# A change to a kernel

A Trainium2 kernel in raw Bass. Each change is traced through the code before it is run; then its result is given, and at the end why.

## The inputs

From the reference program:

~~~python
kernel_name = 'mk_adj_ffn_d1_adj_256_29fe9d'
_drawn_inputs = setup_inputs
def setup_inputs(seed: int = 0):
    np.random.seed(seed)
    _w = jnp.asarray
    def _rec_inputs():
        import jax
        import jax.numpy as jnp
        _gk = jax.random.key(seed)
        x = -0.0005207 + 1.001 * jax.random.normal(jax.random.fold_in(_gk, 1), (8192, 256), jnp.float32)
        _a = jax.random.bernoulli(jax.random.fold_in(_gk, 2), 0.000488281, (8192, 8192))
        adj = _a.astype(jnp.int32)
        return x, adj
    x, adj = _rec_inputs()
    def _L0_gnn_setup():
        import jax, jax.numpy as jnp
        import numpy as np
        ALPHA = 0.2
        MASK_VAL = -9000000000000000.0
        key = jax.random.key(seed)
        k1, k2, k3, k4 = jax.random.split(key, 4)
        N, Fin, Fout = (8192, 256, 256)
        h = jax.random.normal(k1, (N, Fin), dtype=jnp.float32)
        adj = jax.random.randint(k2, (N, N), 0, 2, dtype=jnp.int32)
        W = jax.random.normal(k3, (Fin, Fout), dtype=jnp.float32) * 0.06
        a = jax.random.normal(k4, (2 * Fout, 1), dtype=jnp.float32) * 0.06
        return {'h': h, 'adj': adj, 'W': W, 'a': a}
    _L0_gnn_all = _L0_gnn_setup()
    _L0_gnn_in = {k: v for k, v in _L0_gnn_all.items() if k in ('W', 'a', )}
    del _L0_gnn_all
    def _L0_ffn_setup():
        import jax, jax.numpy as jnp
        import numpy as np
        B, K, D = (512, 16, 256)
        E = 32
        H = int(D * 0.25)
        key = jax.random.key(seed)
        ks = jax.random.split(key, 7)
        d_rs = D ** (-0.5)
        h_rs = H ** (-0.5)
        x = jax.random.normal(ks[0], (B, K, D), dtype=jnp.float32)
        router_w = jax.random.uniform(ks[1], (E, D), jnp.float32, -d_rs, d_rs)
        router_b = jax.random.uniform(ks[2], (E,), jnp.float32, -d_rs, d_rs)
        W1 = jax.random.uniform(ks[3], (E, D, H), jnp.float32, -h_rs, h_rs)
        b1 = jax.random.uniform(ks[4], (E, H), jnp.float32, -h_rs, h_rs)
        W2 = jax.random.uniform(ks[5], (E, H, D), jnp.float32, -d_rs, d_rs)
        b2 = jax.random.uniform(ks[6], (E, D), jnp.float32, -d_rs, d_rs)
        return {'x': x, 'router_w': router_w, 'router_b': router_b, 'W1': W1, 'b1': b1, 'W2': W2, 'b2': b2}
    _L0_ffn_all = _L0_ffn_setup()
    _L0_ffn_in = {k: v for k, v in _L0_ffn_all.items() if k in ('router_w', 'router_b', 'W1', 'b1', 'W2', 'b2', )}
    del _L0_ffn_all
    return {
        "x": x,
        "adj": adj,
        "L0_gnn_W": _L0_gnn_in["W"],
        "L0_gnn_a": _L0_gnn_in["a"],
        "L0_ffn_router_w": _L0_ffn_in["router_w"],
        "L0_ffn_router_b": _L0_ffn_in["router_b"],
        "L0_ffn_W1": _L0_ffn_in["W1"],
        "L0_ffn_b1": _L0_ffn_in["b1"],
        "L0_ffn_W2": _L0_ffn_in["W2"],
        "L0_ffn_b2": _L0_ffn_in["b2"],
    }
def setup_inputs(seed=0):
    import zlib
    import numpy as np
    out = dict(_drawn_inputs(seed))
    spreads = {}
    factors = {'L0_ffn_b1': 6.415}
    for name, (base, spread) in spreads.items():
        noise = np.random.default_rng([zlib.crc32(name.encode()), seed]).standard_normal(out[name].shape)
        drawn = base * np.exp(spread * noise) if base else spread * noise
        out[name] = jnp.asarray(drawn.astype(out[name].dtype))
    for name, factor in factors.items():
        out[name] = (out[name] * factor).astype(out[name].dtype)
    return out
~~~

## The kernel

This version passes the check below. Parts that the changes do not touch are left out, as marked.

~~~python
import concourse.bass as bass
from concourse import mybir
from collections import namedtuple
from contextlib import ExitStack
P = 128
D = 256
DH = D // P
E = 32
H = 64
ROW = 260
Q = 4
TOP = 8
K = 16
KD = 5
# ... lines 15 to 21 stand in the diff
MASK_VAL = -9000000000000000.0
NO_TOKEN = 1.0e6
Does = namedtuple("Does", "ahead search attend fetch prepare load post place")
def gat_moe(nc, x, adj, gW, ga, rw, rb, W1, b1, W2, b2, out, table, region):
    f32, i32, u32 = mybir.dt.float32, mybir.dt.int32, mybir.dt.uint32
    bf16, f8 = mybir.dt.bfloat16, mybir.dt.float8e4
    ALU, ACT, AX = mybir.AluOpType, mybir.ActivationFunctionType, mybir.AxisListType
    N = x.shape[0]
# ... lines 30 to 37 stand in the diff
    assert RING % 2 == 0 and 2 * GROUP >= GROUP + GATHERS and BLOCKS // RING <= E and LAG % 2 == 0 and NS % (2 * GROUP) == 0 and NS >= LAG + 4 and 3 * RING <= BLOCKS <= P
    ctx = ExitStack()
    with ctx:
        def sb(name, shape, dt=f32):
            return ctx.enter_context(nc.sbuf_tensor(name, shape, dt))
        def ps(name, shape, dt=f32):
            return ctx.enter_context(nc.psum_tensor(name, shape, dt))
        def sem(name):
            return ctx.enter_context(nc.semaphore(name))
        ident = sb("ident", [P, P])
# ... lines 48 to 55 stand in the diff
        first_block = sb("first_block", [P, E])
        pad_shift = sb("pad_shift", [P, E])
        token_no = sb("token_no", [P, NS])
# ... lines 59 to 66 stand in the diff
        w_aug = sb("w_aug", [P, DH, D + 2])
        w_raw = sb("w_raw", [P, DH, D])
        w_t = sb("w_t", [P, DH, D])
# ... lines 70 to 76 stand in the diff
        w1_flat = w1_sb[:, :, :, :].rearrange("p e h n -> p (e h n)")
        xg = [w1_flat[:, i * GROUP * D:(i + 1) * GROUP * D].rearrange("p (r d) -> p r d", r=GROUP) for i in range(2)]
        st = sb("st", [P, GROUP, 6])
        mv = sb("mv", [P, GROUP, 2])
# ... lines 81 to 87 left out
        s1 = sb("s1", [P, NS])
# ... lines 89 to 104 stand in the diff
        slot_col = [sb(f"slot_col{i}", [P, KT]) for i in range(2)]
        slot_key = sb("slot_key", [P, 1])
        slot_pick = sb("slot_pick", [P, KT])
        slot_s = sb("slot_s", [P, KT])
# ... lines 109 to 112 left out
        most_tail = sb("most_tail", [1, 1])
# ... lines 114 to 136 left out
        xT2 = sb("xT2", [P, DH, P])
        lg = sb("lg", [P, E])
# ... lines 139 to 141 left out
        oh = sb("oh", [P, E], bf16)
        count = sb("count", [P, E])
        c2 = sb("c2", [P, E])
# ... lines 145 to 170 left out
        w2_b = [sb(f"w2_b{i}", [P, D]) for i in range(2)]
# ... lines 172 to 185 stand in the diff
        consts = sem("consts")
        v_const = sem("v_const")
        pe_w = sem("pe_w")
        v_w = sem("v_w")
# ... lines 190 to 200 left out
        mean_out = sem("mean_out")
# ... lines 202 to 208 stand in the diff
        pe_ends = sem("pe_ends")
        v_ends = sem("v_ends")
        v_to_slot = sem("v_to_slot")
        pe_slot = sem("pe_slot")
        v_slot = sem("v_slot")
# ... lines 214 to 225 left out
        v_place = sem("v_place")
# ... lines 227 to 230 left out
        pe_lg = sem("pe_lg")
        pe_cum = sem("pe_cum")
        xr_in = [sem(f"xr_in{i}") for i in range(2)]
        sc_out = [sem(f"sc_out{i}") for i in range(2)]
        v_flag = sem("v_flag")
        pe_flag = sem("pe_flag")
# ... lines 237 to 254 left out
        v_y = sem("v_y")
# ... lines 256 to 265 stand in the diff
                    step(i * 2 + par, par, i, i * 2 + par > 0, i * 2 + par + 1 < LAG)
            pair(0)
            if LAG > 4:
                with eng.Fori(1, LAG // 2 - 1) as i:
# ... lines 270 to 294 left out
        DV_A = 7
# ... lines 296 to 421 left out
        def _(pool):
# ... lines 423 to 425 left out
            pool.memset(minus_half[:, :], -0.5).then_inc(consts, 1)
            pool.wait_ge(consts, 4)
            pool.nop(nofuse=True)
            pool.affine_select(out=ident[:, :], in_=ident[:, :], compare_op=ALU.not_equal, fill=1.0, base=0,
# ... lines 430 to 438 stand in the diff
            pool.iota(row_code[:, :], [[1, P]], base=1, channel_multiplier=0,
                      allow_small_or_imprecise_dtypes=True).then_inc(consts, 1)
            pool.iota(tail_no[:, :], [[1, KT]], base=0, channel_multiplier=0,
                      allow_small_or_imprecise_dtypes=True).then_inc(consts, 1)
# ... lines 443 to 449 stand in the diff
            for tile, at, step_odd in ((region_base, 0, SPAN - 1), (direction, 1, -2),
                                       (first_block, 0, SPAN - P), (pad_shift, 0, 1 - P)):
                by_pair = SPAN if tile in (region_base, first_block) else 0
                pool.iota(tile[:, :], [[by_pair, E // 2], [step_odd, 2]], base=at, channel_multiplier=0,
                          allow_small_or_imprecise_dtypes=True).then_inc(consts, 1)
            pool.iota(token_no[:, :], [[P, NS]], base=0, channel_multiplier=1,
# ... lines 456 to 462 stand in the diff
                               pad_row[0:1, 0:ROW // 2]).then_inc(tab_out[par], 16)
# ... lines 464 to 558 left out
        def _(act):
            with nc.allow_non_contiguous_dma(reason="two small vectors"):
# ... lines 561 to 572 stand in the diff
                act.nop(nofuse=True)
                for h in range(DH):
                    act.activation(xT[r % 2][:, h, :], psXn[r % 2][:, h * P:(h + 1) * P], ACT.Copy,
# ... lines 576 to 584 stand in the diff
                    transposes(g * GROUP + r, r)
                    if r % 2 == 0:
                        signs(g, par, r // 2)
# ... lines 588 to 595 left out
            def transposes2(w):
                act.wait_ge(pe_t2, w + 1)
                act.wait_ge(pe_lg, w + 1)
                act.activation(xT2[:, :, :].rearrange("p h n -> p (h n)"), psT[:, 0:D], ACT.Copy).then_inc(a_x2, 1)
            def softmax_exp(u):
                act.wait_ge(v_sm, u * VS + VS)
                act.activation(pr[:, :], ee[:, :], ACT.Exp, bias=nmx[:, 0:1], accum_out=den[:, 0:1]).then_inc(a_p, 1)
            def count_tail(u, par):
                act.wait_ge(pe_slot, u + 1)
                act.wait_ge(v_dec, u * VD + VD)
                act.activation(tail_sign[par][:, :], keys[:, bass.ds(u, 1), KD:K].rearrange("p o k -> p (o k)"), ACT.Sign,
# ... lines 607 to 616 stand in the diff
                if do.post:
                    attention_sum(u - 2, par)
                if do.ahead:
                    signs(u + LAG + 1, 1 - par, 0)
# ... lines 621 to 665 left out
        @block.vector
# ... lines 667 to 678 stand in the diff
            v.memset(pen[:, :], 0.0)
            v.memset(mean_sb[:, :], 0.0)
            for par in range(2):
                v.memset(x1[par][:, :], 0.0)
                v.memset(hT[par][:, :], 1.0)
# ... lines 684 to 691 stand in the diff
            for h in range(DH):
                v.tensor_copy(w_aug[:, h, 0:D], w_raw[:, h, :]).then_inc(v_w, 1)
            for h in range(DH):
# ... lines 695 to 745 stand in the diff
                    v.wait_ge(xg_in[par], i * 16 + 16)
# ... lines 747 to 762 left out
            def table_rows(g, par, i, r):
# ... lines 764 to 766 left out
                v.tensor_copy(table_rows_sb[par][:, r, 0:D + 2], psW[r % 2][:, 0:D + 2]).then_inc(v_wh, 1)
            def prepare(g, par, i, behind, ahead):
                next_i = i if par == 0 else i + 1
# ... lines 770 to 800 stand in the diff
            for r in range(GROUP):
                group_stats(0, 0, 0, r)
# ... lines 803 to 809 stand in the diff
            v.wait_ge(v_w, 3 * DH + 2)
            v.tensor_scalar(xmean[:, :], xmean[:, :], 1.0 / N, None, ALU.mult).then_inc(v_w, 1)
            decode_first(LAG - 1)
            decode_rest(LAG - 1)
# ... lines 814 to 818 left out
            def indices(u, par):
                v.wait_ge(v_dec, u * VD + VD)
                v.tensor_scalar(idx[par][:, 0:KD], keys[:, bass.ds(u, 1), 0:KD].rearrange("p o k -> p (o k)"), -1.0, float(N),
# ... lines 822 to 828 stand in the diff
                if not isinstance(u, int) or u >= 2:
                    v.wait_ge(pe_slot_p, u - 1)
                v.scalar_tensor_tensor(out=to_slot[par][:, :], in0=slot_no[:, :], scalar=tail_row[par][:, KT + 1:KT + 2],
                                       in1=begun[:, :], op0=ALU.is_lt, op1=ALU.mult).then_inc(v_to_slot, 1)
            def rows_of_slots(u, par):
                at = u * VT
                v.wait_ge(pe_slot, u + 3)
                v.tensor_copy(slot_row[par][:, :], psW[0][:, 0:KT + 3]).then_inc(v_slot, 1)
                v.wait_ge(v_slot, at + 1)
                v.scalar_tensor_tensor(out=slot_col[par][:, :], in0=tail_no[:, :], scalar=slot_row[par][:, KT:KT + 1],
                                       in1=part_no[:, 0:1].to_broadcast([P, KT]), op0=ALU.add, op1=ALU.is_equal).then_inc(v_slot, 1)
                v.tensor_scalar(to_row[par][:, :], row_code[:, :], slot_row[par][:, KT + 2:KT + 3], None,
                                ALU.is_equal).then_inc(v_slot, 1)
                v.wait_ge(v_slot, at + 2)
                v.tensor_tensor_reduce(out=slot_pick[:, :], in0=slot_row[par][:, 0:KT], in1=slot_col[par][:, :], scale=1.0,
                                       scalar=0.0, op0=ALU.mult, op1=ALU.add, accum_out=slot_key[:, :]).then_inc(v_slot, 1)
                v.wait_ge(v_slot, at + 4)
                v.tensor_scalar(idx[par][:, KD:KD + 1], slot_key[:, :], -1.0, float(N), ALU.mult, ALU.add).then_inc(v_tail_idx, 1)
# ... lines 847 to 873 left out
            def slot_weights(u, par):
                v.wait_ge(pe_slot_p, u + 1)
                v.tensor_tensor_reduce(out=slot_pick[:, :], in0=psW[1][:, 0:KT], in1=slot_col[par][:, :], scale=1.0,
                                       scalar=0.0, op0=ALU.mult, op1=ALU.add, accum_out=slot_p[:, :]).then_inc(v_diag, 1)
                v.wait_ge(v_diag, 3 * u + 2)
                v.tensor_scalar(diag[:, KD, :], to_row[par][:, :], slot_p[:, 0:1], None, ALU.mult).then_inc(v_diag, 1)
# ... lines 880 to 899 left out
            def post_variance(w, par, strip):
                v.wait_ge(v_post, w * VP + 2 * VP + 5)
                v.tensor_scalar(ve2[:, :], x1[par][:, D + 1:D + 2], EPS, None, ALU.add).then_inc(v_post, 1)
                v.tensor_copy(x1[par][:, D + 2:D + 3], token_no[:, bass.ds(strip, 1)]).then_inc(v_post, 1)
            def post_norm(w, par):
                v.wait_ge(pl_rs2, w + 1)
                v.tensor_scalar(xn2[:, :], x1[par][:, 0:D], x1[par][:, D:D + 1], x1[par][:, D + 1:D + 2],
# ... lines 907 to 913 stand in the diff
                v.max(lmax[:, :], lg[:, :]).then_inc(v_place, 1)
            def place_argmax(w):
                v.wait_ge(v_place, w * VE + VE + 2)
                v.nop(nofuse=True)
                v.max_index(lidx[:, :], lmax[:, :], lg[:, :]).then_inc(v_place, 1)
            def place_expert(w):
                v.wait_ge(v_place, w * VE + VE + 3)
                v.tensor_copy(ef[:, :], lidx[:, 0:1]).then_inc(v_place, 1)
            def place_one_hot(w):
                v.wait_ge(v_place, w * VE + VE + 4)
                v.scalar_tensor_tensor(out=oh[:, :], in0=expert_no[:, :], scalar=ef[:, 0:1], in1=direction[:, :],
# ... lines 925 to 932 stand in the diff
                                       op0=ALU.mult, op1=ALU.add, accum_out=posf[:, :]).then_inc(v_place, 1)
            def place_position(w, par):
# ... lines 935 to 944 stand in the diff
# ... lines 945 to 961 left out
            def step(u, par, do):
# ... lines 963 to 968 left out
                if do.place:
# ... lines 970 to 980 stand in the diff
# ... lines 981 to 983 left out
# ... lines 984 to 1031 stand in the diff
            rounds(v, step)
            v.tensor_reduce(mx[:, :], keys[:, :, K - 1], AX.X, ALU.max).then_inc(v_flag, 1)
            v.tensor_reduce(nmx[:, :], most_words[:, :], AX.X, ALU.max).then_inc(v_flag, 1)
            v.wait_ge(v_flag, 2)
# ... lines 1036 to 1042 stand in the diff
            v.wait_ge(v_flag, 6)
            flag = v.value_load(flag_i[0:1, 0:1], min_val=0, max_val=4 * P)
            with v.If(flag > 0):
# ... lines 1046 to 1048 left out
                def dense(t, par):
                    A = t * DV_STRIP + 1
# ... lines 1051 to 1151 left out
        def _(pe):
            pe.sem_inc(pe_xT, 2)
            pe.sem_inc(pe_wh, 2)
# ... lines 1155 to 1162 stand in the diff
                    pe.wait_ge(v_w, fh)
                    pe.nop(nofuse=True)
                for kh in range(DH):
                    mm = pe.transpose(psT[:, kh * P:(kh + 1) * P], w_raw[:, kh, fh * P:(fh + 1) * P], ident[:, :])
# ... lines 1167 to 1169 left out
            for kh in range(DH):
                for fh in range(DH):
                    mm = pe.matmul(psL[:, 2 * kh:2 * kh + 2], w_t[:, fh, kh * P:(kh + 1) * P], a_sb[:, fh, :],
# ... lines 1173 to 1179 stand in the diff
                pe.wait_ge(v_xn, s + 1 + 2 * GROUP)
                pe.wait_ge(a_xT, 2 * s + 2)
                pe.nop(nofuse=True)
                for h in range(DH):
                    mm = pe.transpose(psXn[r % 2][:, h * P:(h + 1) * P], xn[r % 2][:, h * P:(h + 1) * P], ident[:, :])
                mm.then_inc(pe_xT, 1)
            def table_rows(s, r):
# ... lines 1187 to 1189 left out
                for h in range(DH):
# ... lines 1191 to 1202 stand in the diff
            pe.nop(nofuse=True)
            for h in range(DH):
                mm = pe.matmul(psW[0][0:1, 0:D + 2], xmean[:, h:h + 1], w_aug[:, h, :],
                               start=(h == 0), stop=(h == DH - 1))
            mm.then_inc(pe_w, 1)
            pe.wait_ge(v_wh, NS + 3)
# ... lines 1209 to 1223 stand in the diff
            def tail_scores(u, par):
                pe.wait_ge(v_slot_s, u + 1)
                if not isinstance(u, int) or u:
# ... lines 1227 to 1241 left out
            def post_transposes(w):
# ... lines 1243 to 1245 left out
                for h in range(DH):
# ... lines 1247 to 1287 stand in the diff
                def dense(t, par):
# ... lines 1289 to 1311 left out
            def block_hidden(b, r, turn):
                pe.wait_ge(a_xb, b + 1)
                for h in range(DH):
                    mm = pe.matmul(psH[r % 2][:, 0:P], w1_b[r % 2][:, h, :], xTb[r % 2][:, h, :],
                                   start=(h == 0), stop=(h == DH - 1))
                mm.then_inc(pe_h, 1)
            def block_output(b, r, turn):
                pe.wait_ge(a_hT, b + 1)
                if isinstance(b, int) and b + 2 >= BLOCKS:
                    pe.wait_ge(v_w2, b + 1)
                    pe.nop(nofuse=True)
# ... lines 1323 to 1333 stand in the diff
    import numpy as np
    import concourse.bacc as bacc
    from concourse.bass_utils import run_bass_kernel_spmd as run
# ... lines 1337 to 1342 left out
    N = arrays["in_x"].shape[0]
# ... lines 1344 to 1348 left out
~~~

## The check

Each version is built for the chip and then run in the instruction-level simulator with its race detector on. The run must end, and the outputs must be finite and agree with the reference within bounds. A version can fail by a data race, a semaphore race, a deadlock, NaN or inf, wrong values, a read of memory that it has not written, or a refusal by the build. The simulator fills memory that was never written with NaN and refuses most reads of bytes that still belong to an earlier tile.

## Change 1, to the kernel above

~~~diff
--- before.py
+++ after.py
@@ -15,7 +15,7 @@
 KT = K - KD
 GATHERS = KD + 1
 RING = 6
-KEPT = 4
+FOLD = 8
 GROUP = 8
 EPS = 1e-5
 ALPHA = 0.2
@@ -30,8 +30,10 @@
     NS = N // P
     LAG = NS // GROUP
     C = N // Q
-    WORDS = C // KEPT
-    CAND = Q * TOP * KEPT
+    WORDS = C // FOLD
+    CAND = K * FOLD
+    UNIT = 4096
+    NONE_WORD = 1.75 - 2 ** FOLD
     SPAN = N + 2 * P
     BLOCKS = NS + E - 1
     NULL_ROW = E // 2 * SPAN
@@ -48,8 +50,11 @@
         ones_f = sb("ones_f", [P, P])
         ones_b = sb("ones_b", [P, P], bf16)
         before = sb("before", [P, P], bf16)
-        byte_sign = sb("byte_sign", [P, Q * TOP, KEPT], i32)
-        code_base = sb("code_base", [P, Q, TOP, KEPT])
+        fold_w = sb("fold_w", [P, FOLD, P], f8)
+        word_no = sb("word_no", [P, Q, WORDS], bf16)
+        share = sb("share", [P, P], bf16)
+        fields = sb("fields", [P, K, FOLD + 1], i32)
+        code_base = sb("code_base", [P, K, FOLD])
         expert_no = sb("expert_no", [P, E])
         region_base = sb("region_base", [P, E])
         direction = sb("direction", [P, E])
@@ -59,8 +64,7 @@
         slot_no = sb("slot_no", [P, P])
         row_code = sb("row_code", [P, P])
         tail_no = sb("tail_no", [P, KT])
-        before_f = sb("before_f", [P, P])
-        upto_f = sb("upto_f", [P, P])
+        upto = sb("upto", [P, P], bf16)
         minus_half = sb("minus_half", [P, GROUP])
         part_no = sb("part_no", [P, 1])
         pad_row = sb("pad_row", [P, ROW])
@@ -70,7 +74,7 @@
         a_sb = sb("a_sb", [P, DH, 2])
         rw_sb = sb("rw_sb", [E, D])
         rw_t = sb("rw_t", [P, DH, E])
-        rb_sb = sb("rb_sb", [1, E])
+        rb_sb = sb("rb_sb", [P, E])
         w1_sb = sb("w1_sb", [P, E, DH, H])
         b1_t = sb("b1_t", [H, E])
         w2_sb = sb("w2_sb", [H + 1, E, D])
@@ -89,16 +93,18 @@
         s2 = sb("s2", [P, NS])
         raw_all = sb("raw_all", [P, Q * C], i32)
         raw = [raw_all[:, q * C:(q + 1) * C] for q in range(Q)]
-        sg = [[sb(f"sg{i}{q}", [P, C], f8) for q in range(Q)] for i in range(2)]
+        sg = [sb(f"sg{i}", [P, Q, C], f8) for i in range(2)]
         top_word = sb("top_word", [P, Q, TOP])
-        top_pos = sb("top_pos", [P, Q, TOP], u32)
-        bits = sb("bits", [P, Q * TOP, KEPT], i32)
+        rest_word = sb("rest_word", [P, Q * TOP])
+        word16 = sb("word16", [P, K])
+        word_i = sb("word_i", [P, K], i32)
+        bits = sb("bits", [P, K, FOLD + 1], i32)
         code = sb("code", [P, CAND])
         key = sb("key", [P, CAND])
         key2 = sb("key2", [P, CAND])
         key16 = sb("key16", [P, K])
         keys = sb("keys", [P, NS, K])
-        tails = sb("tails", [P, NS])
+        tails = sb("tails", [P, NS], bf16)
         tail_sign = [sb(f"tail_sign{i}", [P, KT]) for i in range(2)]
         tail_row = [sb(f"tail_row{i}", [P, KT + 3]) for i in range(2)]
         slot_row = [sb(f"slot_row{i}", [P, KT + 3]) for i in range(2)]
@@ -172,14 +178,14 @@
         hT = [sb(f"hT{i}", [P, P]) for i in range(2)]
         yb = [sb(f"yb{i}", [P, D]) for i in range(2)]
         tok = [sb(f"tok{i}", [P, 1], u32) for i in range(2)]
-        psP = ps("psP", [P, 512])
+        psF = [ps(f"psF{i}", [P, 512]) for i in range(2)]
         psW = [ps(f"psW{i}", [P, 512]) for i in range(2)]
         psO = [ps(f"psO{i}", [P, 512]) for i in range(2)]
         psT = ps("psT", [P, 512])
         psL = ps("psL", [P, 512])
-        psC = ps("psC", [P, 512])
-        psXn = [psP, psO[0]]
-        psX = [psP, psW[0]]
+        psC = psL
+        psXn = [psT, psO[0]]
+        psX = [psF[0], psW[0]]
         psH = [psL, psW[1]]
         const_in = sem("const_in")
         ffn_in = sem("ffn_in")
@@ -202,7 +208,8 @@
         raw_in = [sem(f"raw_in{q}") for q in range(Q)]
         a_sg = sem("a_sg")
         v_top = sem("v_top")
-        v_find = sem("v_find")
+        pe_fold = sem("pe_fold")
+        v_fold_w = sem("v_fold_w")
         v_dec = sem("v_dec")
         v_idx = sem("v_idx")
         a_tail = sem("a_tail")
@@ -256,10 +263,9 @@
         y_out = [sem(f"y_out{i}") for i in range(2)]
         VP = 8
         VE = 9
-        VD = 8
+        VD = 12
         VS = 5
         VT = 4
-        NONE_WORD = -float(_word_of_signs(0xB8B8B8B8))
         def groups(eng, step):
             def pair(i):
                 for par in range(2):
@@ -430,9 +436,7 @@
                                pattern=[[-1, P]], channel_multiplier=1).then_inc(consts, 1)
             pool.affine_select(out=before[:, :], in_=ones_b[:, :], compare_op=ALU.is_gt, fill=0.0, base=0,
                                pattern=[[1, P]], channel_multiplier=-1).then_inc(consts, 1)
-            pool.affine_select(out=before_f[:, :], in_=ones_f[:, :], compare_op=ALU.is_gt, fill=0.0, base=0,
-                               pattern=[[1, P]], channel_multiplier=-1).then_inc(consts, 1)
-            pool.affine_select(out=upto_f[:, :], in_=ones_f[:, :], compare_op=ALU.is_ge, fill=0.0, base=0,
+            pool.affine_select(out=upto[:, :], in_=ones_b[:, :], compare_op=ALU.is_ge, fill=0.0, base=0,
                                pattern=[[1, P]], channel_multiplier=-1).then_inc(consts, 1)
             pool.iota(slot_no[:, :], [[1, P]], base=0, channel_multiplier=0,
                       allow_small_or_imprecise_dtypes=True).then_inc(consts, 1)
@@ -443,7 +447,7 @@
             for par in range(2):
                 pool.iota(tail_row[par][:, KT + 2:KT + 3], [[0, 1]], base=1, channel_multiplier=1,
                           allow_small_or_imprecise_dtypes=True).then_inc(consts, 1)
-            pool.iota(code_base[:, :, :, :], [[-C, Q], [0, TOP], [-1, KEPT]], base=N, channel_multiplier=0,
+            pool.iota(code_base[:, :, :], [[0, K], [-WORDS, FOLD]], base=N, channel_multiplier=0,
                       allow_small_or_imprecise_dtypes=True).then_inc(consts, 1)
             pool.iota(expert_no[:, :], [[1, E]], base=0, channel_multiplier=0,
                       allow_small_or_imprecise_dtypes=True).then_inc(consts, 1)
@@ -456,7 +460,7 @@
                       allow_small_or_imprecise_dtypes=True).then_inc(consts, 1)
             pool.iota(part_no[:, :], [[0, 1]], base=0, channel_multiplier=1,
                       allow_small_or_imprecise_dtypes=True).then_inc(consts, 1)
-            pool.wait_ge(v_const, 6)
+            pool.wait_ge(v_const, 11)
             pool.nop(nofuse=True)
             for par in range(2):
                 pool.dma_start(table[N:N + 1, par * (ROW // 2):(par + 1) * (ROW // 2)],
@@ -561,12 +565,12 @@
                 act.dma_start(a_sb[:, :, 0:1], ga[D:2 * D, :].rearrange("(h p) o -> p h o", p=P)).then_inc(const_in, 16)
                 act.dma_start(a_sb[:, :, 1:2], ga[0:D, :].rearrange("(h p) o -> p h o", p=P)).then_inc(const_in, 16)
             act.dma_start(rw_sb[:, :], rw[:, :]).then_inc(const_in, 16)
-            act.dma_start(rb_sb[:, :], rb.rearrange("(o n) -> o n", o=1)).then_inc(const_in, 16)
+            act.dma_start(rb_sb[:, :], rb.rearrange("(o n) -> o n", o=1).to_broadcast([P, E])).then_inc(const_in, 16)
             act.sem_inc(a_xT, 4)
             act.sem_inc(a_sg, Q)
             act.sem_inc(a_h, 2)
             act.sem_inc(a_x2, 1)
-            act.wait_ge(v_const, 7)
+            act.wait_ge(v_const, 12)
             def transposes(s, r):
                 act.wait_ge(pe_xT, s + 1 + 2)
                 act.wait_ge(pe_wh, s + 1)
@@ -576,9 +580,9 @@
                                    accum_out=xsum[:, h, bass.ds(s, 1)]).then_inc(a_xT, 1)
             def signs(t, par, q):
                 act.wait_ge(raw_in[q], t * 16 + 16)
-                act.wait_ge(v_find, t * Q + q + 1)
+                act.wait_ge(pe_fold, t * 2 + q // 2 + 1)
                 act.nop(nofuse=True)
-                act.activation(sg[par][q][:, :], raw[q], ACT.Sign, bias=minus_half[:, 0:1],
+                act.activation(sg[par][:, q, :], raw[q], ACT.Sign, bias=minus_half[:, 0:1],
                                saturate=False).then_inc(a_sg, 1)
             def group(g, par, i, behind, ahead):
                 for r in range(GROUP):
@@ -607,10 +611,12 @@
                                accum_out=tails[:, bass.ds(u, 1)]).then_inc(a_tail, 1)
                 act.activation(tail_row[par][:, 0:KT], keys[:, bass.ds(u, 1), KD:K].rearrange("p o k -> p (o k)"),
                                ACT.Copy).then_inc(a_tail, 1)
-            for q in range(Q):
+            for q in range(2):
                 signs(LAG, 0, q)
             for u in range(2):
                 count_tail(u, u)
+            for q in range(2, Q):
+                signs(LAG, 0, q)
             def step(u, par, do):
                 if do.prepare:
                     count_tail(u + 2, par)
@@ -667,12 +673,17 @@
         def _(v):
             v.sem_inc(v_wh, 2)
             v.sem_inc(v_xn, 2 * GROUP)
-            v.sem_inc(v_find, 2 * Q)
+            v.sem_inc(v_top, Q)
             v.sem_inc(v_post, 2 * VP)
             v.sem_inc(v_place, VE)
             v.sem_inc(v_y, RING)
-            for r in range(KEPT):
-                v.memset(byte_sign[:, :, r], _int32(0x80 << (8 * r))).then_inc(v_const, 1)
+            for j in range(FOLD):
+                v.memset(fields[:, :, j], 2 * UNIT << j).then_inc(v_const, 1)
+            v.memset(fields[:, :, FOLD], 2 * UNIT - 1).then_inc(v_const, 1)
+            v.memset(share[:, :], 2.0 / P)
+            half = WORDS // 2
+            for q in range(Q):
+                v.memset(word_no[P // 2:P, q, :], q * C / UNIT)
             v.memset(most_words[:, :], NONE_WORD).then_inc(v_const, 1)
             v.memset(pad_row[:, 0:D + 2], 0.0)
             v.memset(pad_row[:, D + 2:ROW], NO_TOKEN)
@@ -684,8 +695,14 @@
                 v.memset(w1_b[par][:, :, :], 0.0)
                 v.memset(w2_b[par][:, :], 0.0)
             v.memset(slot_s[:, :], 0.0).then_inc(v_const, 1)
-            v.wait_ge(consts, 21)
+            v.wait_ge(consts, 20)
             v.tensor_copy(count[:, :], region_base[:, :]).then_inc(v_const, 1)
+            for j in range(FOLD):
+                v.tensor_scalar(fold_w[:, j, :], ident[:, :], float(1 << j), None, ALU.mult)
+            for k in range(2):
+                v.tensor_scalar(word_no[0:P // 2, :, k * half:(k + 1) * half],
+                                slot_no[0:P // 2, 0:half].unsqueeze(1).to_broadcast([P // 2, Q, half]),
+                                float(k * half), 1.0 / UNIT, ALU.add, ALU.mult).then_inc(v_fold_w, 1)
             for h in range(DH):
                 v.wait_ge(pe_w, h + 1)
                 v.tensor_copy(w_t[:, h, :], psT[:, 0:D]).then_inc(v_w, 1)
@@ -695,51 +712,64 @@
                 v.wait_ge(pe_w, DH + 1)
                 v.tensor_copy(w_aug[:, h, D:D + 2], psL[:, 2 * h:2 * h + 2]).then_inc(v_w, 1)
             v.wait_ge(pe_w, DH + 2)
-            v.tensor_copy(rw_t[:, :, :], psC[:, 0:DH * E].rearrange("p (h e) -> p h e", h=DH)).then_inc(v_w, 1)
-            def search(t, par, q):
-                v.wait_ge(a_sg, t * Q + q + 1 + Q)
+            v.tensor_copy(rw_t[:, :, :], psW[0][:, 0:DH * E].rearrange("p (h e) -> p h e", h=DH)).then_inc(v_w, 1)
+            def search(t, q):
+                v.wait_ge(pe_fold, t * 2 + q // 2 + 5)
                 v.nop(nofuse=True)
-                words = sg[par][q][:, :].bitcast(f32)
-                v.max(top_word[:, q, :], words).then_inc(v_top, 1)
-            def find(t, par, q):
-                words = sg[par][q][:, :].bitcast(f32)
-                v.wait_ge(v_top, t * Q + q + 1)
+                v.max(top_word[:, q, :], psF[q // 2][:, q % 2 * WORDS:(q % 2 + 1) * WORDS]).then_inc(v_top, 1)
+            def merge_first(t):
+                v.wait_ge(v_top, t * Q + 2 * Q)
                 v.nop(nofuse=True)
-                v.max_index(top_pos[:, q, :], top_word[:, q, :], words).then_inc(v_find, 1)
+                v.max(word16[:, 0:TOP], top_word[:, :, :].rearrange("p q n -> p (q n)")).then_inc(v_dec, 1)
+            def merge_rest(t):
+                v.wait_ge(v_dec, t * VD + 1)
+                v.nop(nofuse=True)
+                v.match_replace(rest_word[:, :], word16[:, 0:TOP], top_word[:, :, :].rearrange("p q n -> p (q n)"),
+                                -float(2 ** FOLD)).then_inc(v_dec, 1)
+            def merge_second(t):
+                v.wait_ge(v_dec, t * VD + 2)
+                v.nop(nofuse=True)
+                v.max(word16[:, TOP:K], rest_word[:, :]).then_inc(v_dec, 1)
             def decode_words(t):
-                v.wait_ge(v_find, t * Q + Q + 2 * Q)
-                v.tensor_tensor(bits[:, :, :],
-                                top_word[:, :, :].rearrange("p q n -> p (q n)").bitcast(i32).unsqueeze(2).to_broadcast([P, Q * TOP, KEPT]),
-                                byte_sign[:, :, :], ALU.bitwise_and).then_inc(v_dec, 1)
-                v.scalar_tensor_tensor(out=code[:, :].rearrange("p (n r) -> p n r", r=KEPT),
-                                       in0=top_pos[:, :, :].rearrange("p q n -> p (q n)").unsqueeze(2).to_broadcast([P, Q * TOP, KEPT]),
-                                       scalar=-float(KEPT),
-                                       in1=code_base[:, :, :, :].rearrange("p q n r -> p (q n) r"),
-                                       op0=ALU.mult, op1=ALU.add).then_inc(v_dec, 1)
+                at = t * VD
+                v.wait_ge(v_dec, at + 3)
+                v.tensor_scalar(word_i[:, :], word16[:, :], float(2 ** FOLD - 1), float(UNIT), ALU.add, ALU.mult).then_inc(v_dec, 1)
                 v.tensor_tensor(most_words[:, :], most_words[:, :], top_word[:, :, TOP - 1], ALU.max).then_inc(v_dec, 1)
+            def decode_bits(t):
+                at = t * VD
+                v.wait_ge(v_dec, at + 4)
+                v.tensor_tensor(bits[:, :, :], word_i[:, :].unsqueeze(2).to_broadcast([P, K, FOLD + 1]), fields[:, :, :],
+                                ALU.bitwise_and).then_inc(v_dec, 1)
+            def decode_columns(t):
+                at = t * VD
+                v.wait_ge(v_dec, at + 6)
+                v.scalar_tensor_tensor(out=code[:, :].rearrange("p (n r) -> p n r", r=FOLD),
+                                       in0=bits[:, :, FOLD:FOLD + 1].to_broadcast([P, K, FOLD]), scalar=-1.0,
+                                       in1=code_base[:, :, :], op0=ALU.mult, op1=ALU.add).then_inc(v_dec, 1)
             def decode_keys(t):
                 at = t * VD
-                v.wait_ge(v_dec, at + 3)
-                v.scalar_tensor_tensor(out=key[:, :], in0=bits[:, :, :].rearrange("p n r -> p (n r)"), scalar=0.0,
-                                       in1=code[:, :], op0=ALU.is_equal, op1=ALU.mult).then_inc(v_dec, 1)
+                v.wait_ge(v_dec, at + 7)
+                v.scalar_tensor_tensor(out=key[:, :].rearrange("p (n r) -> p n r", r=FOLD), in0=bits[:, :, 0:FOLD], scalar=0.0,
+                                       in1=code[:, :].rearrange("p (n r) -> p n r", r=FOLD),
+                                       op0=ALU.is_gt, op1=ALU.mult).then_inc(v_dec, 1)
             def decode_first(t):
                 at = t * VD
-                v.wait_ge(v_dec, at + 4)
+                v.wait_ge(v_dec, at + 8)
                 v.nop(nofuse=True)
                 v.max(key16[:, 0:TOP], key[:, :]).then_inc(v_dec, 1)
             def decode_rest(t):
                 at = t * VD
-                v.wait_ge(v_dec, at + 5)
+                v.wait_ge(v_dec, at + 9)
                 v.nop(nofuse=True)
                 v.match_replace(key2[:, :], key16[:, 0:TOP], key[:, :], 0.0).then_inc(v_dec, 1)
             def decode_second(t):
                 at = t * VD
-                v.wait_ge(v_dec, at + 6)
+                v.wait_ge(v_dec, at + 10)
                 v.nop(nofuse=True)
                 v.max(key16[:, TOP:K], key2[:, :]).then_inc(v_dec, 1)
             def decode_keep(t):
                 at = t * VD
-                v.wait_ge(v_dec, at + 7)
+                v.wait_ge(v_dec, at + 11)
                 v.tensor_copy(keys[:, bass.ds(t, 1), :], key16[:, :].unsqueeze(1)).then_inc(v_dec, 1)
             def group_stats(g, par, i, r):
                 if r == 0:
@@ -770,31 +800,35 @@
                 for r in range(GROUP):
                     normalise(g, par, r)
                     if behind and r == 0:
+                        search(g - 1, 2)
+                        search(g - 1, 3)
+                        merge_first(g - 1)
+                    if behind and r == 1:
+                        merge_rest(g - 1)
+                        merge_second(g - 1)
+                    if behind and r == 2:
                         decode_words(g - 1)
+                        decode_bits(g - 1)
+                    if behind and r == 3:
+                        decode_columns(g - 1)
                         decode_keys(g - 1)
-                    if behind and r == 1:
+                    if behind and r == 4:
                         decode_first(g - 1)
-                    if behind and r == 2:
                         decode_rest(g - 1)
-                    if behind and r == 3:
+                    if behind and r == 5:
                         decode_second(g - 1)
-                    if behind and r == 4:
                         decode_keep(g - 1)
                     if r >= 2:
                         table_rows(g, par, i, r - 2)
-                        if r % 2 == 0:
-                            search(g, par, r // 2 - 1)
-                        else:
-                            find(g, par, r // 2 - 1)
                     if ahead and r >= GROUP // 2:
                         for k in range(2):
                             group_stats(g + 1, 1 - par, next_i, (r - GROUP // 2) * 2 + k)
                 if ahead:
                     group_variances(g + 1)
                 table_rows(g, par, i, GROUP - 2)
-                search(g, par, Q - 1)
                 table_rows(g, par, i, GROUP - 1)
-                find(g, par, Q - 1)
+                search(g, 0)
+                search(g, 1)
                 v.wait_ge(v_wh, g * GROUP + GROUP + 2)
                 v.tensor_copy(s2[:, bass.ds(g * GROUP, GROUP)], table_rows_sb[par][:, :, D])
                 v.tensor_copy(s1[:, bass.ds(g * GROUP, GROUP)], table_rows_sb[par][:, :, D + 1]).then_inc(v_s, 1)
@@ -803,7 +837,14 @@
             group_variances(0)
             v.memset(G_all[:, :, :], 0.0)
             groups(v, prepare)
+            search(LAG - 1, 2)
+            search(LAG - 1, 3)
+            merge_first(LAG - 1)
+            merge_rest(LAG - 1)
+            merge_second(LAG - 1)
             decode_words(LAG - 1)
+            decode_bits(LAG - 1)
+            decode_columns(LAG - 1)
             decode_keys(LAG - 1)
             v.wait_ge(a_xT, 2 * NS + 4)
             v.tensor_reduce(xmean[:, :], xsum[:, :, :], AX.X, ALU.add).then_inc(v_w, 1)
@@ -822,7 +863,7 @@
                                 ALU.mult, ALU.add).then_inc(v_idx, 1)
             def slots_of_rows(u, par):
                 v.wait_ge(pe_ends, u + 1)
-                v.tensor_copy(tail_row[par][:, KT:KT + 2], psP[:, 0:2]).then_inc(v_ends, 1)
+                v.tensor_copy(tail_row[par][:, KT:KT + 2], psW[0][:, D:D + 2]).then_inc(v_ends, 1)
                 v.wait_ge(v_ends, 2 * u + 1)
                 v.tensor_scalar(begun[:, :], slot_no[:, :], tail_row[par][:, KT:KT + 1], None, ALU.is_ge).then_inc(v_ends, 1)
                 v.wait_ge(v_ends, 2 * u + 2)
@@ -907,7 +948,7 @@
                                 ALU.subtract, ALU.mult).then_inc(v_post, 1)
             def place_logits(w):
                 v.wait_ge(pe_lg, w + 2)
-                v.tensor_copy(lg[:, :], psL[:, 0:E]).then_inc(v_place, 1)
+                v.tensor_tensor(lg[:, :], psL[:, 0:E], rb_sb[:, :], ALU.add).then_inc(v_place, 1)
             def place_best(w):
                 v.wait_ge(v_place, w * VE + VE + 1)
                 v.nop(nofuse=True)
@@ -925,8 +966,8 @@
                                        op0=ALU.is_equal, op1=ALU.mult).then_inc(v_place, 1)
             def place_ranks(w):
                 v.wait_ge(pe_cum, w + 1)
-                v.tensor_tensor(c2[:, :], psC[:, 0:E], count[:, :], ALU.add).then_inc(v_place, 1)
-                v.tensor_tensor(count[:, :], psC[:, E:2 * E], count[:, :], ALU.add).then_inc(v_place, 1)
+                v.tensor_tensor(c2[:, :], psC[:, 2 * E:3 * E], count[:, :], ALU.add).then_inc(v_place, 1)
+                v.tensor_tensor(count[:, :], psC[:, 3 * E:4 * E], count[:, :], ALU.add).then_inc(v_place, 1)
             def place_pick(w):
                 v.wait_ge(v_place, w * VE + VE + 7)
                 v.tensor_tensor_reduce(out=c3[:, :], in0=c2[:, :], in1=oh[:, :], scale=1.0, scalar=0.0,
@@ -935,10 +976,10 @@
                 v.wait_ge(v_place, w * VE + VE + 8)
                 v.scalar_tensor_tensor(out=posu[par][:, :], in0=posf[:, :], scalar=-1.0, in1=posf[:, :],
                                        op0=ALU.mult, op1=ALU.max).then_inc(v_place, 1)
-            for u in range(2):
-                slots_of_rows(u, u)
+            slots_of_rows(0, 0)
             indices(0, 0)
             rows_of_slots(0, 0)
+            slots_of_rows(1, 1)
             def post_all(w, par, i16, strip):
                 post_min(w)
                 post_elu(w)
@@ -970,11 +1011,11 @@
                     place_logits(y)
                     place_best(y)
                 if do.search:
-                    search(t, par, 0)
+                    search(t, 0)
                 if do.place:
                     place_argmax(y)
                 if do.search:
-                    find(t, par, 0)
+                    search(t, 1)
                 if do.place:
                     place_expert(y)
                 if do.attend:
@@ -984,48 +1025,51 @@
                 if do.post:
                     post_min(w)
                 if do.search:
-                    search(t, par, 1)
-                    find(t, par, 1)
+                    search(t, 2)
                 if do.attend:
                     row_weights(u, par)
                 if do.post:
                     post_elu(w)
-                if do.fetch:
-                    rows_of_slots(u + 1, 1 - par)
+                if do.search:
+                    search(t, 3)
+                if do.attend:
+                    slot_weights(u, par)
                 if do.post:
                     post_x1(w, par, half_up(w, par), None if isinstance(w, int) and w < 2 else half_done(w, par))
                 if do.search:
-                    search(t, par, 2)
-                if do.attend:
-                    slot_weights(u, par)
+                    merge_first(t)
                 if do.post:
                     post_stats(w, par)
                 if do.search:
-                    find(t, par, 2)
+                    merge_rest(t)
                 if do.post:
                     post_mean(w, par)
                 if do.search:
-                    search(t, par, 3)
+                    merge_second(t)
                 if do.post:
                     post_variance(w, par, w)
+                if do.fetch:
+                    rows_of_slots(u + 1, 1 - par)
                 if do.search:
-                    find(t, par, 3)
+                    decode_words(t)
+                    decode_bits(t)
                 if do.place:
                     place_ranks(y)
-                if do.prepare:
-                    slots_of_rows(u + 2, par)
+                if do.search:
+                    decode_columns(t)
                 if do.place:
                     place_pick(y)
                 if do.search:
-                    decode_words(t)
+                    decode_keys(t)
                 if do.place:
                     place_position(y, 1 - par)
-                if do.search:
-                    decode_keys(t)
                 if do.post:
                     post_norm(w, par)
                 if do.search:
                     decode_first(t)
+                if do.prepare:
+                    slots_of_rows(u + 2, par)
+                if do.search:
                     decode_rest(t)
                     decode_second(t)
                     decode_keep(t)
@@ -1036,7 +1080,7 @@
             v.tensor_scalar(flagc[:, 0:1], mx[:, :], 0.0, None, ALU.is_gt).then_inc(v_flag, 1)
             v.tensor_scalar(flagc[:, 1:2], nmx[:, :], NONE_WORD, None, ALU.is_gt).then_inc(v_flag, 1)
             v.wait_ge(pe_flag, 1)
-            v.tensor_reduce(most_tail[:, :], psC[0:1, 0:NS], AX.X, ALU.max).then_inc(v_flag, 1)
+            v.tensor_reduce(most_tail[:, :], psC[0:1, P:P + NS], AX.X, ALU.max).then_inc(v_flag, 1)
             v.wait_ge(v_flag, 5)
             v.scalar_tensor_tensor(out=flag_i[0:1, 0:1], in0=most_tail[:, :], scalar=float(P), in1=psL[0:1, 0:1],
                                    op0=ALU.is_gt, op1=ALU.add).then_inc(v_flag, 1)
@@ -1155,8 +1199,9 @@
             pe.sem_inc(pe_o, 2)
             pe.sem_inc(pe_lg, 1)
             pe.sem_inc(pe_slot, 2)
+            pe.sem_inc(pe_fold, 4)
             pe.wait_ge(const_in, 16 * 5)
-            pe.wait_ge(consts, 21)
+            pe.wait_ge(consts, 20)
             pe.nop(nofuse=True)
             for fh in range(DH):
                 if fh:
@@ -1173,7 +1218,7 @@
                                    start=(fh == 0), stop=(fh == DH - 1))
             mm.then_inc(pe_w, 1)
             for h in range(DH):
-                mm = pe.transpose(psC[:, h * E:(h + 1) * E], rw_sb[:, h * P:(h + 1) * P], ident[0:E, 0:E])
+                mm = pe.transpose(psW[0][:, h * E:(h + 1) * E], rw_sb[:, h * P:(h + 1) * P], ident[0:E, 0:E])
             mm.then_inc(pe_w, 1)
             pe.wait_ge(v_w, 3 * DH)
             def transposes(s, r):
@@ -1191,12 +1236,25 @@
                     mm = pe.matmul(psW[r % 2][:, 0:D + 2], xT[r % 2][:, h, :], w_aug[:, h, :],
                                    start=(h == 0), stop=(h == DH - 1))
                 mm.then_inc(pe_wh, 1)
+            def fold(t, par, h):
+                pe.wait_ge(a_sg, t * Q + 2 * h + 2 + Q)
+                pe.wait_ge(v_top, t * Q + 2 * h + 2)
+                pe.nop(nofuse=True)
+                words = psF[h][:, :].rearrange("p (q w) -> p q w", q=2)
+                for j in range(FOLD):
+                    pe.matmul(words, fold_w[:, j, :], sg[par][:, 2 * h:2 * h + 2, j * WORDS:(j + 1) * WORDS],
+                              start=(j == 0), stop=False)
+                pe.matmul(words, share[:, :], word_no[:, 2 * h:2 * h + 2, :], start=False, stop=True).then_inc(pe_fold, 1)
             def group(g, par, i, behind, ahead):
                 for r in range(GROUP):
                     transposes(g * GROUP + r, r)
                     if r:
                         table_rows(g * GROUP + r - 1, r - 1)
+                    if r == GROUP - 2:
+                        fold(g, par, 0)
                 table_rows(g * GROUP + GROUP - 1, GROUP - 1)
+                fold(g, par, 1)
+            pe.wait_ge(v_fold_w, 2)
             groups(pe, group)
             pe.wait_ge(v_w, 3 * DH + 3)
             pe.wait_ge(v_wh, NS + 2)
@@ -1209,15 +1267,13 @@
             def tail_ends(u):
                 pe.wait_ge(a_tail, 2 * u + 1)
                 if not isinstance(u, int) or u:
-                    pe.wait_ge(v_ends, 2 * u - 1)
+                    pe.wait_ge(v_slot, u * VT - VT + 1)
                 pe.nop(nofuse=True)
-                pe.matmul(psP[:, 0:1], before_f[:, :], tails[:, bass.ds(u, 1)], start=True, stop=True)
-                pe.matmul(psP[:, 1:2], upto_f[:, :], tails[:, bass.ds(u, 1)], start=True, stop=True).then_inc(pe_ends, 1)
+                pe.matmul(psW[0][:, D:D + 1], before[:, :], tails[:, bass.ds(u, 1)], start=True, stop=True)
+                pe.matmul(psW[0][:, D + 1:D + 2], upto[:, :], tails[:, bass.ds(u, 1)], start=True, stop=True).then_inc(pe_ends, 1)
             def tail_slots(u, par):
                 pe.wait_ge(v_to_slot, u + 1)
                 pe.wait_ge(a_tail, 2 * u + 2)
-                if not isinstance(u, int) or u:
-                    pe.wait_ge(v_slot, u * VT - VT + 1)
                 pe.nop(nofuse=True)
                 pe.matmul(psW[0][:, 0:KT + 3], to_slot[par][:, :], tail_row[par][:, :], start=True, stop=True
                           ).then_inc(pe_slot, 1)
@@ -1247,41 +1303,46 @@
                     mm = pe.transpose(psT[:, h * P:(h + 1) * P], xn2[:, h * P:(h + 1) * P], ident[:, :])
                 mm.then_inc(pe_t2, 1)
             def logits(w):
-                pe.wait_ge(v_place, w * VE + 1)
+                pe.wait_ge(v_place, w * VE + 7)
                 pe.wait_ge(a_x2, w + 2)
                 pe.nop(nofuse=True)
                 for h in range(DH):
-                    pe.matmul(psL[:, 0:E], xT2[:, h, :], rw_t[:, h, :], start=(h == 0), stop=False)
-                pe.matmul(psL[:, 0:E], ones_f[0:1, :], rb_sb[:, :], start=False, stop=True).then_inc(pe_lg, 1)
+                    mm = pe.matmul(psL[:, 0:E], xT2[:, h, :], rw_t[:, h, :], start=(h == 0), stop=(h == DH - 1))
+                mm.then_inc(pe_lg, 1)
             def ranks(w):
                 pe.wait_ge(v_place, w * VE + VE + 5)
-                pe.matmul(psC[:, 0:E], before[:, :], oh[:, :], start=True, stop=True)
-                pe.matmul(psC[:, E:2 * E], ones_b[:, :], oh[:, :], start=True, stop=True).then_inc(pe_cum, 1)
+                pe.matmul(psC[:, 2 * E:3 * E], before[:, :], oh[:, :], start=True, stop=True)
+                pe.matmul(psC[:, 3 * E:4 * E], ones_b[:, :], oh[:, :], start=True, stop=True).then_inc(pe_cum, 1)
             pe.wait_ge(v_w, 3 * DH + 1)
+            fold(LAG, 0, 0)
             for u in range(2):
                 tail_ends(u)
-            for u in range(2):
                 tail_slots(u, u)
             def step(u, par, do):
                 if do.attend:
                     tail_scores(u, par)
-                if do.prepare:
-                    tail_ends(u + 2)
+                if do.search:
+                    fold(u + LAG, par, 1)
                 if do.place:
                     ranks(u - 3)
                 if do.attend:
                     tail_weights(u, par)
                     weighted_sum(u, par)
                 if do.prepare:
-                    tail_slots(u + 2, par)
+                    tail_ends(u + 2)
                 if do.post:
                     post_transposes(u - 2)
+                if do.ahead:
+                    fold(u + LAG + 1, 1 - par, 0)
+                if do.post:
                     logits(u - 2)
+                if do.prepare:
+                    tail_slots(u + 2, par)
             rounds(pe, step)
             pe.wait_ge(v_flag, 4)
             pe.matmul(psL[0:1, 0:1], flagc[:, 0:1], ones_f[:, 0:1], start=True, stop=False)
             pe.matmul(psL[0:1, 0:1], flagc[:, 1:2], ones_f[:, 0:1], start=False, stop=True)
-            pe.matmul(psC[0:1, 0:NS], ones_f[:, 0:1], tails[:, :], start=True, stop=True).then_inc(pe_flag, 1)
+            pe.matmul(psC[0:1, P:P + NS], ones_b[:, 0:1], tails[:, :], start=True, stop=True).then_inc(pe_flag, 1)
             pe.wait_ge(v_flag, 6)
             flag = pe.value_load(flag_i[0:1, 0:1], min_val=0, max_val=4 * P)
             with pe.If(flag > 0):
@@ -1323,11 +1384,6 @@
                 pe.matmul(psO[r % 2][:, 0:D], hT[r % 2][:, :], w2_b[r % 2][:, :],
                           start=True, stop=True).then_inc(pe_y, 1)
             blocks_loop(pe, [(block_transposes, 1), (block_hidden, 2), (block_output, 3)])
-def _int32(bits):
-    return bits - (1 << 32) if bits >> 31 else bits
-def _word_of_signs(bits):
-    import numpy as np
-    return abs(float(np.array([bits], np.uint32).view(np.float32)[0]))
 _INS = ["x", "adj", "L0_gnn_W", "L0_gnn_a", "L0_ffn_router_w", "L0_ffn_router_b",
         "L0_ffn_W1", "L0_ffn_b1", "L0_ffn_W2", "L0_ffn_b2"]
 def kernel(**inputs):
~~~

### Trace

1. Hunks in order.
- Constants: FOLD=8, WORDS=256, CAND=128, UNIT=4096, NONE_WORD=1.75-256.
- Tiles: fold_w, word_no, share, fields, code_base, upto, rb_sb [P,E], sg as one tile per parity, rest_word, word16, word_i, bits; tails becomes bf16.
- PSUM: psF[0..1] added, psP and own psC gone, psC=psL, psXn[0]=psT, psX[0]=psF[0].
- Semaphores: v_find goes; pe_fold and v_fold_w come; VD=12.
- Pool: one affine_select fewer, new code_base iota, v_const wait 11.
- ACT: rb broadcast, v_const wait 12, signs gated by pe_fold, prologue order.
- Vector: new memsets, search on PSUM, merges, decode, tail ends from psW[0], bias add, ranks at columns 64..127, step order, flag column.
- PE: rw transposes in psW[0], fold, tail_ends/tail_slots waits, logits, ranks, flag matmul.

2. Initial counts. Pool loses one `consts` increment, and 21 becomes 20 in both waits. v_const: 8 fields, 1 low field, most_words, slot_s give 11; count gives 12. Pool waits 11, ACT waits 12. The count copy waits for consts 20, all of which precede Pool's wait on v_const, so there is no cycle.

3. PSUM total: psF 2, psW 2, psO 2, psT, psL make 8 banks. A fold output is 2*256 fp32 = 2 KiB, exactly one bank. The group starts with start at j=0 and ends with share; nothing else writes psF[h] in between.

4. Fold arithmetic. Weights 1..128 fit fp8 and the signs are ±1, so an empty word is -255. Share is 1/64: 64 lower partitions give w/4096, 64 upper give q*0.5. The sum is q*0.5 + w/4096. In bf16, w up to 255 has 8 significant bits, exact. The fp32 sum needs about 20 bits, exact. Writers: the memsets of share and word_no and the fold_w multiplies precede the two v_fold_w increments on the Vector queue; PE waits for 2. Here ACT/DVE are strict FIFO by the Trainium skill's TensorE page, and its VectorE page has the next op start after the pipe empties unless the op is not held. These writes are followed by more writes in quadrant 0, and word_no's two ops with in-order completion; no gap is visible.

5. Decode. (word+255)*4096 = sum of b_j*8192*2^j + q*2048 + w. The maximum is near 2.1 million, below 2^24. The low field 8191 holds at most 6144+255. Bit j is 8192<<j. The column is q*2048+w+256j, and code_base gives N-256j, so the key is N-column, as `indices` expects. Example: q=3, w=255, j=7 gives 8191, key 1. Bits are at most 2^20, exact when read as fp32. AND runs on two int32 operands, legal.

6. v_dec: merge 1,2,3; word_i 4; most_words 5; bits 6; columns 7; keys 8; first 9; rest 10; second 11; keep 12. The waits +1,+2,+3,+4,+6,+7,+8,+9,+10,+11 match, and VD=12 fits count_tail and indices.

7. Fold handshake. search(t,q) waits 2t+q//2+5: with 4 initial, fold(t,h) brings pe_fold to 2t+h+5. fold(t,h) waits v_top 4t+2h+2: with 4 initial that is the second search of (t-1) in that half. signs(t,q) waits 2t+q//2+1, which is fold(t-2,h). For t=8, q=2: 18 = 4+14, fold(6,1). merge_first waits 4t+8, after four searches. Each is exact.

8. Could phase one deadlock? PE g=0: fold(0,0) after r=6 needs signs 0 and 1, issued on ACT by r=2. fold(0,1) needs q=3, issued at r=6, and v_top 4. Vector ends g=0 with search 0 and 1; search 2 and 3 come in g=1 after normalise. fold(1,1) waits v_top 8, met there. Last group: searches 2 and 3 and all merges follow `groups`. No cycle.

9. psW[0] for rw transposes: table_rows(0,0) writes it after PE waited only v_w 6. Could the rw_t copy still be reading? The first xT needs xn, which Vector makes after the rw_t copy in FIFO order, and PE waits v_xn. That chain orders it. psT as psXn[0] is guarded by v_w 6, which covers both w_t copies.

10. Tail ends in psW[0][256:258], beside slots 0:14. tail_ends(u) waits v_slot 4u-3, the slot_row copy of u-1. tail_slots(u) waits v_to_slot u+1, after the ends copy. Prologue: ends(0), slots(0), ends(1) wait v_slot 1; Vector runs slots_of_rows(0), rows_of_slots(0), slots_of_rows(1). It runs. Middle u=10: tail_ends(12) waits v_slot 45 from rows_of_slots(11), in Vector step 10 before slots_of_rows(12). tail_slots(12) stands last on PE. rows_of_slots(12) in step 11 finds it. tail_row[par] is rewritten by count_tail(u+2) only after pe_slot u+3.

11. psC=psL. logits(w) waits v_place 9w+7: the initial 9, 9(w-1), and 7 for place_ranks of w-1. ranks(w) waits 9w+14, the one-hot of w, after place_logits(w) read the bank. So PE and Vector do not meet in that bank. ranks start bits clear nothing that still accumulates. Final flag: the psL[0,0] group is closed before the P:P+NS matmul; data is kept, since first_mm clears bits, not data. Vector reads after pe_flag.

12. PE step order. fold(u+8,1) needs signs 2 and 3 of that strip from the prologue or ACT's preceding step; the ACT placement of q 1..3 is in omitted lines. fold(u+9,0) follows post_transposes(u-2) and needs search(u+8,0..1), early in Vector's step. transposes2 waits pe_lg w+1, the preceding logits, so it does not need the logits behind this fold. Last step: do.ahead is off for the strip beyond. No cycle in the printed lines.

13. rb_sb is broadcast from DRAM, counted in const_in 80; Vector reaches it through pe_w. place_logits has one PSUM input. tails in bf16 holds at most 11, exact; accum_out into bf16 could meet a builder check, on which the Trainium skill does not say. before/upto bf16 are 0/1.

14. NONE_WORD = -254.25. Empty words are -255+q*0.5+w/4096: for q=2 at least -254, for q=3 about -253.44. The eighth word of q=3 is therefore always above the threshold, so flagc[:,1] is 1 on every partition and flag is at least 128, within 4*P. What follows is the `If(flag > 0)` dense path. It is meant to give the exact result without the sparse search; its body is largely omitted. That costs time, and gives wrong values only if dense itself is faulty. True overflow is still flagged: eight occupied words exceed the threshold, and sixteen occupied words make the sixteenth key positive. Dense PE lines now see psC as psL, which the print does not let one check.

15. Space: about 2.4 KiB of tiles leave and about 5 KiB come, a small growth; the total cannot be formed.

16. Weighing: the counts close everywhere printed. The clear blemish is the threshold, which sends every run to the fallback and should keep values right. The riskiest new access is Vector's search of psF beside PE's fold, closed by `pe.wait_ge(v_top, t * Q + 2 * h + 2)`. The remaining risks are the dense path under the psL alias, its run time, and the bf16 accumulator. The forecast is a pass.

Verdict before the run: it passes the check (chance of passing: 62 in 100).

### Result

The version was refused by the build.

~~~text
ValueError: Not accumulating in float32! This might be a precision bug. Fix or silence `with nc.allow_low_precision(reason=...):`
  line 1403, in kernel: gat_moe(nc, *args)
  line 562, in gat_moe: @block.scalar
  line 617, in _: count_tail(u, u)
  line 610, in count_tail: act.activation(tail_sign[par][:, :], keys[:, bass.ds(u, 1), KD:K].rearrange("p o k -> p (o k)"), ACT.Sign,
~~~

## Trying a fix

Step 13 named this fault: `accum_out` writes `tails`, now bf16, so the build stops at `count_tail`, line 610. The sum needs an fp32 tile and a cast ordered by a wait, which keeps the bf16 matmuls. Step 14's misplaced `NONE_WORD` is mended too.

~~~diff
--- before.py
+++ after.py
@@ -34,5 +34,5 @@
     CAND = K * FOLD
     UNIT = 4096
-    NONE_WORD = 1.75 - 2 ** FOLD
+    NONE_WORD = 2.75 - 2 ** FOLD
     SPAN = N + 2 * P
     BLOCKS = NS + E - 1
@@ -106,4 +106,5 @@
         keys = sb("keys", [P, NS, K])
         tails = sb("tails", [P, NS], bf16)
+        tail_count = sb("tail_count", [P, NS])
         tail_sign = [sb(f"tail_sign{i}", [P, KT]) for i in range(2)]
         tail_row = [sb(f"tail_row{i}", [P, KT + 3]) for i in range(2)]
@@ -214,4 +215,5 @@
         v_idx = sem("v_idx")
         a_tail = sem("a_tail")
+        a_tail_count = sem("a_tail_count")
         pe_ends = sem("pe_ends")
         v_ends = sem("v_ends")
@@ -609,5 +611,7 @@
                 act.wait_ge(v_dec, u * VD + VD)
                 act.activation(tail_sign[par][:, :], keys[:, bass.ds(u, 1), KD:K].rearrange("p o k -> p (o k)"), ACT.Sign,
-                               accum_out=tails[:, bass.ds(u, 1)]).then_inc(a_tail, 1)
+                               accum_out=tail_count[:, bass.ds(u, 1)]).then_inc(a_tail_count, 1)
+                act.wait_ge(a_tail_count, u + 1)
+                act.activation(tails[:, bass.ds(u, 1)], tail_count[:, bass.ds(u, 1)], ACT.Copy).then_inc(a_tail, 1)
                 act.activation(tail_row[par][:, 0:KT], keys[:, bass.ds(u, 1), KD:K].rearrange("p o k -> p (o k)"),
                                ACT.Copy).then_inc(a_tail, 1)
~~~

The sum is fp32 and the cast exact, since it is at most 11. The cast takes over the first `a_tail` increment, so every `a_tail` count stands. The threshold -253.25 lies above the largest empty word, about -253.44, and below the smallest occupied one, -253. New costs are 256 bytes per partition, one semaphore, and one more activation and wait per `count_tail`. A further build refusal or a race that this refusal hid remains the main risk, so a pass is only moderately likely. Chance of passing: 62 in 100.

The patched version was refused by the build.

~~~text
ValueError: tensor_scalar writes dt.float8e4: the fp8 conversion does not saturate (a value past the largest finite magnitude becomes ±inf). Pass saturate=True to clamp to the finite range in the same instruction, or saturate=False for the stock conversion.
  line 1407, in kernel: gat_moe(nc, *args)
  line 676, in gat_moe: @block.vector
  line 705, in _: v.tensor_scalar(fold_w[:, j, :], ident[:, :], float(1 << j), None, ALU.mult)
~~~

### A second try, on top of the first

The run shows the first fault gone: the build passes `count_tail`, and a refusal that it hid now shows at line 705. `fold_w` is declared f8, and `v.tensor_scalar(fold_w[:, j, :], ident[:, :], float(1 << j), None, ALU.mult)` states no conversion for values past the fp8 range. The change added that line. The message asks for one of two conversions. `ident` holds 0 and 1 and `j` runs from 0 to 7, so the products are 0 and the powers of two from 1 to 128. All are finite and exact in fp8, so no element can reach inf. The repair states the stock conversion, `saturate=False`, as `signs` does for `sg`. The only other printed fp8 writer is `signs`, which already carries it.

~~~diff
--- before.py
+++ after.py
@@ -703,5 +703,5 @@
             v.tensor_copy(count[:, :], region_base[:, :]).then_inc(v_const, 1)
             for j in range(FOLD):
-                v.tensor_scalar(fold_w[:, j, :], ident[:, :], float(1 << j), None, ALU.mult)
+                v.tensor_scalar(fold_w[:, j, :], ident[:, :], float(1 << j), None, ALU.mult, saturate=False)
             for k in range(2):
                 v.tensor_scalar(word_no[0:P // 2, :, k * half:(k + 1) * half],
~~~

The message itself offers the argument, and every weight from 1 to 128 is stored exactly, so the folded words keep their values. The patch adds no instruction, count or tile. What remains is what the two refusals hid: the rest of the build, the fp8 and bf16 matmuls of one accumulation group, and the race detector on the new handshakes between `fold` and `search`. The printed counts close, so a pass is somewhat more likely than not. Chance of passing: 66 in 100.

The patched version passed the check.

The run confirms that the build accepts the version and that the check passes; it was not run on a chip. For the check the patch cures both refusals: the sum is accumulated in float32, and `fold_w` states its conversion. `saturate=False` only tells the builder to use the stock conversion; that is sound here because every weight is finite and exact in fp8. The bf16 matmuls stay, at the price of one more activation and wait per `count_tail`. The new `NONE_WORD` was not tested alone, and the pass does not show which branch ran.

## Why change 1 failed

An activation's `accum_out` tile has to be float32 unless the build is told otherwise, and a `tensor_scalar` that converts to fp8 has to state whether it saturates. Both rules come from the messages. Before the change `tails` was float32 and `fold_w` did not exist; the fp8 writes of `signs` already carried `saturate=False`. The activation-table page of the Trainium skill says that the accumulator adds fp32 results.

On a chip. The build refuses this version, so no program exists and nothing reaches a chip.

The trace in hindsight. Step 13 reached the first place: "accum_out into bf16 could meet a builder check". It left the matter there, and step 16 listed it last among the remaining risks. A refusal over those lines would come before any question of order or value, so the doubt deserved more weight. That a sum up to 11 is exact in bf16 does not answer a rule about dtype.

Step 4 checked that the weights fit fp8 but not how the write is stated. The diff shows `saturate=False` on the activation in `signs`, which writes the fp8 tile `sg`, and nothing of the kind on the multiply into `fold_w`.

By step 14's arithmetic `flagc[:, 1:2]` would always be 1 in the failing version, whose refusal comes before any run. The patched version moves the threshold to -253.25, between the empty and the occupied words.

To carry over. When a tile that serves as an activation's `accum_out` is narrowed from float32, sum into a float32 tile and cast it after a wait, or silence the check with a stated reason, as its message offers; exact sums alone do not satisfy the builder. When an activation or a `tensor_scalar` converts its result into an fp8 tile, check that it states `saturate`, as the activation in `signs` does.
